# A change to a kernel

A Trainium2 kernel in raw Bass. Each change is traced through the code before it is run; then its result is given, and at the end why.

## The inputs

The reference program's inputs, by name, type and shape:

~~~text
L0_attn_x: float32 [1, 2048, 128]
L0_attn_Wq: float32 [128, 128]
L0_attn_Wk: float32 [128, 128]
L0_attn_Wv: float32 [128, 128]
L0_attn_Wqkv: float32 [384, 128]
L0_attn_bqkv: float32 [384]
L0_attn_Wop: float32 [32, 128]
L0_attn_W2: float32 [1, 32]
L0_attn_b2: float32 [1]
L0_ffn_Wqkv: float32 [6, 128, 3072]
L0_ffn_q_scale: float32 [6, 64]
L0_ffn_k_scale: float32 [6, 64]
L0_ffn_Wo: float32 [6, 1024, 128]
L0_ffn_ln_g: float32 [6, 128]
L0_ffn_ln_b: float32 [6, 128]
L0_ffn_W1: float32 [6, 128, 682]
L0_ffn_b1: float32 [6, 682]
L0_ffn_W2: float32 [6, 341, 128]
L0_ffn_b2: float32 [6, 128]
~~~

## The kernel

This version passes the check below. Parts that the changes do not touch are left out, as marked.

~~~python
from contextlib import ExitStack
import concourse.bass as bass
from concourse import mybir
F32 = mybir.dt.float32
I32 = mybir.dt.int32
BF16 = mybir.dt.bfloat16
ALU = mybir.AluOpType
ACT = mybir.ActivationFunctionType
AX = mybir.AxisListType.X
P = 128
L = 2048
D = 128
HALF = D // 2
TILES = L // P
DEPTH = 6
HEADS = 16
DH = 64
PAIRS = HEADS // 2
INNER = HEADS * DH
WIN = 32
WINS = P // WIN
SLOTS = 2 * WIN
HID = int(D * 4 * 2 / 3)
HCH = (HID + P - 1) // P
CHUNK = [min(P, HID - c * P) for c in range(HCH)]
UNITS = DEPTH * TILES
DUOS = UNITS // 2
W2T = 2 * P
PAD = WIN
EPS = 1e-5
QK_SCALE = 8.0
NEG = -1e30
MAGIC = float(0x5F3759DF - (1 << 22) - (1 << 31))
FOLD_STEP = 9
LN_PARTS = ((0, 0, 16), (1, 0, 12), (1, 12, 16), (2, 0, 4), (2, 4, 8), (2, 8, 12), (2, 12, 16))
STEPS = UNITS + 7
GH = 4
GD = D // GH
LEARNED = 32
WINDOWS = (32.0, 64.0, 128.0, 256.0)
BIG = 1e18
class Step:
    def __init__(self, s, block):
        self.s, self.block = s, block
    def on(self, lag):
        return 0 <= self.s - lag < UNITS
    def unit(self, lag):
        return self.s - lag
    def tiles(self, u):
        return self.block * UNITS + min(max(u + 1, 0), UNITS)
    def duo_on(self, lag):
        return (self.s - lag) % 2 == 0 and 0 <= (self.s - lag) // 2 < DUOS
    def duo(self, lag):
        return (self.s - lag) // 2
    def duos(self, d):
        return self.block * DUOS + min(max(d + 1, 0), DUOS)
    def roots(self, s):
        full = self.block * (UNITS + 3)
        return full + (max(s + 1, 0) if s < UNITS else UNITS + min((s - UNITS) // 2 + 1, 3))
def folded_at(st):
    if st.block or not st.on(0):
        return None
    u = st.unit(0)
    if 1 <= u <= 4:
        return 0, u - 1
    layer, phase = u // TILES + 1, u % TILES - FOLD_STEP
    return (layer, phase) if layer < DEPTH and 0 <= phase < 4 else None
def shifts(block, u):
    return block * (UNITS // 3) + u // 3 + 1 if u >= 0 else 0
def duo_col(d):
    return PAD + d % (TILES // 2) * W2T
def duo_layer(d):
    return d // (TILES // 2)
def wait(eng, sem, value):
    if value > 0:
        eng.wait_ge(sem, value)
def steps(block, body):
    for s in range(STEPS):
        body(Step(s, block))
def build(nc, x, fWqkv, fqs, fks, fWo, fg, fb, fW1, fb1, fW2, fb2,
          aWqT, aWqkvT, abqkT, abv, aWopT, aW2T, ab2,
          c_rope, c_decay, c_mask, c_ident, c_dist, out):
    vo_scr = nc.dram_tensor("vo_scr", (DEPTH, P, HEADS * D), F32, kind="Internal").ap()
    w1_scr = nc.dram_tensor("w1_scr", (DEPTH, P, 2 * HID), F32, kind="Internal").ap()
    ctx = ExitStack()
    with ctx:
        def sb(name, shape, dt=F32):
            return ctx.enter_context(nc.sbuf_tensor(name, shape, dt))
        def sem(name):
            return ctx.enter_context(nc.semaphore(name))
        x_res = sb("x_res", [P, TILES, D])
        stream = sb("stream", [P, PAD + L + 2])
        spare = sb("spare", [P, P], BF16)
# ... lines 94 to 113 left out
        ARENA = 30400
        arena = sb("arena", [P, ARENA])
        used = [0]
        def carve(n):
            a = arena[:, used[0]:used[0] + n]
            used[0] += n
            assert used[0] <= ARENA, used[0]
            return a
# ... lines 122 to 131 left out
        prob_t = carve(INNER)
        g_t = [carve(HEADS * W2T).rearrange("p (h j t) -> p h j t", h=HEADS, j=2) for _ in range(2)]
        xn = carve(W2T)
        xn_t = carve(W2T)
        gelu = carve(HCH * W2T).rearrange("p (c t) -> p c t", c=HCH)
        hid = carve(HCH * W2T).rearrange("p (c t) -> p c t", c=HCH)
        small0 = used[0]
        junk = carve(2 * P)
# ... lines 140 to 146 left out
        small1 = used[0]
        table = [carve(4 * DH) for _ in range(3)]
        f_wv, f_wo, f_wvt = carve(INNER), carve(INNER), carve(INNER)
        used[0] = stage0
        ln_scratch = carve(TILES * D)
        mask_in = hid.rearrange("p c t -> p (c t)")[:, 0:4 * SLOTS].rearrange("p (e t k) -> p e t k", e=2, t=2)
        used[0] = 0
        g_q = carve(L)
        g_k = carve(L)
        g_v = carve(L).rearrange("p (t d) -> p t d", d=D)
        g_dist = carve(L)
        g_s = [[carve(L) for _ in range(2)] for _ in range(2)]
        g_pt = [carve(L) for _ in range(GH)]
        g_mask = [[carve(L) for _ in range(2)],
                  [w_vo[:, 1].rearrange("p h n -> p (h n)"), w_qk[:, 1, :]]]
        g_relu, g_in = g_pt[0], g_pt[1]
        g_xt, g_h = g_s[0][0], g_s[0][1][:, 0:512]
        g_w = carve(D + 3 * D + LEARNED + 1)
        g_w2 = carve(GH)
        g_bqk = carve(2)
        g_bv = carve(D)
        g_b2 = carve(1)
        g_thr = carve(TILES * GH).rearrange("p (t h) -> p t h", h=GH)
        g_dx = carve(TILES)
        g_mx = carve(2 * 2 * 4).rearrange("p (b e c) -> p b e c", b=2, e=2)
        g_nm = carve(2 * 2).rearrange("p (b e) -> p b e", b=2)
        g_sum = carve(GH * 2)
        g_rs = carve(GH * 2)
        g_ot = carve(P)
        G_UNITS = TILES * GH // 2
        g_chunks, g_groups = [], []
        for n in range(G_UNITS):
            keys = L - n // 2 * P
            widths = [min(512, keys - c) for c in range(0, keys, 512)]
            first = len(g_chunks) and g_chunks[-1][-1][0] + 1
            g_chunks.append([(first + c, c, w) for c, w in enumerate(widths)])
            first = len(g_groups) and g_groups[-1][-1][0] + 1
            g_groups.append([(first + e * len(widths) + c, e, c, w) for e in range(2) for c, w in enumerate(widths)])
        ln_between = arena[:, 2 * L:3 * L]
        def ln_tile(n, t):
            if n == 2:
                c0 = (3 - t // 4) * 512 + t % 4 * D
                return g_dist[:, c0:c0 + D]
            return (ln_scratch, ln_between)[n][:, t * D:(t + 1) * D]
        A = ctx.enter_context(nc.psum_tensor("ps_a", [P, 1024], F32))
        TT = ctx.enter_context(nc.psum_tensor("ps_t", [P, 1024], F32))
        T = [TT[:, n * 512:(n + 1) * 512] for n in range(2)]
        S = ctx.enter_context(nc.psum_tensor("ps_s", [P, 1024], F32))
        H = [ctx.enter_context(nc.psum_tensor(f"ps_h{n}", [P, 512], F32)) for n in range(2)]
        def s_bank(k, e):
            return (A, S)[k % 2][:, e * 512:e * 512 + 512]
        def t_bank(gidx):
            return (T[0], T[1], H[1][:])[gidx % 3]
        def start_bank(g):
            return (T[0], T[1], S[:, 0:512], S[:, 512:1024])[g]
        def post_banks(g):
            return ((T[0], T[1]), (A[:, 0:512], A[:, 512:1024]), (T[0], T[1]), (S[:, 0:512], S[:, 512:1024]))[g]
        def ln_bank(n, g):
            return (A[:, 0:512], A[:, 512:1024], T[0], T[1])[g] if n == 1 else start_bank(g)
        (const_in, gain_in, late_in, id_in, x_in, w0_in, w1_in, w_in, g_win, zero_done, misc_done, cast_done, out_done) = map(
            sem, "const_in gain_in late_in id_in x_in w0_in w1_in w_in g_win zero_done misc_done cast_done out_done".split())
        shifted = [sem(f"shifted{n}") for n in range(3)]
        spare_done = sem("spare_done")
        start_lo, start_hi = map(sem, "start_lo start_hi".split())
        (ln_stats, ln_mv, ln_rstd, ln_norm, ln_ps, ln_lo) = map(
            sem, "ln_stats ln_mv ln_rstd ln_norm ln_ps ln_lo".split())
        post_ps, post_add, stream_in = map(sem, "post_ps post_add stream_in".split())
        fold_in, wvt_ps, wvt_sb, vo_ps, vo_sb, bias_ps, bias_sb, w1g_done, fold_out0, fold_out1 = map(
# ... lines 215 to 232 left out
        g_tps, g_pt_sb, g_ops, g_otsb, g_ops2, g_rsd, g_upd = map(
            sem, "g_tps g_pt_sb g_ops g_otsb g_ops2 g_rsd g_upd".split())
        CONST_DMAS, GAIN_DMAS, LATE_DMAS = 6, 7, 15
        G_DMAS = 7 + GH
        def weights_in(block, layer):
            return 16 * 2 * layer if block == 0 else 16 * (2 * (DEPTH - 1) + 8 + 4 * max(layer - 1, 0))
        block = ctx.enter_context(nc.Block())
        @block.sync
        def _(sp):
            for t0 in range(0, TILES, 4):
                sp.dma_start(x_res[:, t0:t0 + 4, :],
                             x[0].rearrange("(t p) d -> p t d", p=P)[:, t0:t0 + 4, :]).then_inc(x_in, 16)
            def load_fold(layer):
                sp.dma_start(f_wv, fWqkv[layer][:, 2 * INNER:3 * INNER]).then_inc(fold_in, 16)
                sp.dma_start(f_wo.rearrange("p (c n) -> p c n", c=PAIRS),
                             fWo[layer].rearrange("(c p) n -> p c n", p=P)).then_inc(fold_in, 16)
            def load_w1(layer):
                sp.dma_start(w_1[:, layer % 2, :], fW1[layer]).then_inc(w1_in, 16)
            def load_w2(layer, landed):
                sp.dma_start(w_2[:, layer % 2, :].rearrange("p (c n) -> p c n", c=HCH), fW2[layer]).then_inc(landed, 16)
            def load_qk(layer):
                sp.dma_start(w_qk[:, layer % 2, :], fWqkv[layer][:, 0:2 * INNER]).then_inc(w_in, 16)
                load_w2(layer, w_in)
            def load_folded(layer):
                sp.dma_start(w_vo[:, layer % 2].rearrange("p h n -> p (h n)"), vo_scr[layer]).then_inc(w_in, 16)
                sp.dma_start(w_1[:, layer % 2, :], w1_scr[layer]).then_inc(w_in, 16)
            def load_gain(l0, l1, landed):
                gain = qk_gain[:].rearrange("p l (a h d) -> p l a h d", a=4, h=2)
                for a, src in ((0, fqs), (2, fks)):
                    row = src.rearrange("l (h d) -> l h d", h=2)
                    sp.dma_start(qk_gain[:, l0:l1, a * DH:(a + 1) * DH], src[l0:l1].partition_broadcast(P))\
                      .then_inc(landed, 16)
                    for h in range(2):
                        sp.dma_start(gain[:, l0:l1, a + 1, h, :], row[l0:l1, 1 - h, :].partition_broadcast(P))\
                          .then_inc(landed, 16)
            sp.dma_start(ident[:], c_ident).then_inc(id_in, 16)
# ... lines 269 to 280 left out
            for c in range(HCH):
                for e in range(2):
                    sp.dma_start(b1_in[0:CHUNK[c], :, c, e],
                                 fb1[:, e * HID + c * P:e * HID + c * P + CHUNK[c]].rearrange("l k -> k l"),
                                 allow_slow_non_contiguous=True)\
                      .then_inc(late_in, 16)
            load_w2(0, late_in)
            def shift_rows(st):
                u = st.unit(0)
                here, above = x_win[u % 3], x_win[(u - 1) % 3]
                sp.wait_ge(xw_sb, st.tiles(u))
                wait(sp, mean_ps, st.tiles(u - 3))
                sp.dma_start(here[WIN:P, 0, :], here[0:P - WIN, 1, :]).then_inc(shifted[u % 3], 16)
                sp.dma_start(here[0:WIN, 0, :], above[P - WIN:P, 1, :]).then_inc(shifted[u % 3], 16)
            def store_folded(layer):
                sp.wait_ge(vo_sb, 2 * layer + 2)
                sp.wait_ge(w1g_done, layer + 1)
                sp.dma_start(vo_scr[layer], w_vo[:, layer % 2].rearrange("p h n -> p (h n)"))\
                  .then_inc(fold_out[layer % 2], 16)
                sp.dma_start(w1_scr[layer], w_1[:, layer % 2, :]).then_inc(fold_out[layer % 2], 16)
# ... lines 301 to 322 left out
            def second_stack(st):
                if not st.on(0):
                    return
                u = st.unit(0)
                shift_rows(st)
                layer, t = u // TILES + 1, u % TILES
                if 2 <= layer < DEPTH and t == 8:
                    sp.wait_ge(y2_ps, DUOS + (layer - 1) * TILES // 2)
                    load_qk(layer)
                    load_folded(layer)
# ... lines 333 to 337 left out
            for dst, src in ((g_dist, c_dist), (g_w[:, 0:D], aWqT), (g_w[:, D:4 * D], aWqkvT),
                             (g_w[:, 4 * D:4 * D + LEARNED], aWopT),
                             *((g_w[g * LEARNED:(g + 1) * LEARNED, 4 * D + LEARNED:4 * D + LEARNED + 1], aW2T)
                               for g in range(GH)),
                             (g_bqk, abqkT), (g_bv, abv.partition_broadcast(P)), (g_b2, ab2.partition_broadcast(P))):
                sp.dma_start(dst, src).then_inc(g_win, 16)
# ... lines 344 to 349 left out
            for g in range(4):
                sp.wait_ge(post_add, 4 + g + 1)
                sp.dma_start(out[0].rearrange("(t p) d -> p t d", p=P)[:, 4 * g:4 * g + 4, :],
                             x_res[:, 4 * g:4 * g + 4, :]).then_inc(out_done, 16)
            sp.wait_ge(out_done, 4 * 16)
        @block.gpsimd
        def _(pool):
            pool.memset(half_pow[:], -0.5).then_inc(misc_done, 1)
            def layer_norm_rstd(part):
                n, t0, t1 = LN_PARTS[part]
                pool.wait_ge(ln_mv, part + 1)
                pool.tensor_scalar(rstd[:, t0:t1], mv[:, t0:t1, 1], EPS, None, ALU.add).then_inc(ln_rstd, 1)
                pool.wait_ge(ln_rstd, 2 * part + 1)
                pool.tensor_tensor(rstd[:, t0:t1], rstd[:, t0:t1], half_pow[:, t0:t1], ALU.pow).then_inc(ln_rstd, 1)
            def make_table(st, u):
                wait(pool, t1_k, st.tiles(u - 3))
                wait(pool, sw_k, st.tiles(u - 3))
                if st.block == 0 and u == 4:
                    pool.wait_ge(late_in, 16 * LATE_DMAS)
                pool.tensor_tensor(table[u % 3], rope[:, u % TILES, :], qk_gain[:, u // TILES, :], ALU.mult)\
                    .then_inc(table_ready, 1)
            def body(st):
                def swap_halves(u, n, raw_s, sw_s):
                    tab = table[u % 3][:, (2 * n + 1) * DH:(2 * n + 2) * DH]
                    pool.wait_ge(table_ready, st.tiles(u))
                    pool.wait_ge(raw_s, st.tiles(u))
                    pool.tensor_tensor(swapped.rearrange("p (c d) -> p c d", d=DH),
                                       raw[n].rearrange("p (c d) -> p c d", d=DH),
                                       tab.unsqueeze(1).to_broadcast([P, HEADS, DH]), ALU.mult).then_inc(sw_s, 1)
                def add_swapped(u, n, sw_s, t1_s, add_s):
                    r = rot[n][u % 2]
                    pool.wait_ge(sw_s, st.tiles(u))
                    pool.wait_ge(t1_s, st.tiles(u))
                    pool.tensor_tensor(r, r, swapped, ALU.add).then_inc(add_s, 1)
                def normalise(u, n, add_s, rot_s):
                    r = rot[n][u % 2].rearrange("p (h d) -> p h d", d=DH)
                    pool.wait_ge(add_s, st.tiles(u))
                    pool.wait_ge(root_done, st.roots(u))
                    pool.tensor_tensor(r, r, rn[u % 2][:, n * HEADS:(n + 1) * HEADS].unsqueeze(2)
                                       .to_broadcast([P, HEADS, DH]), ALU.mult).then_inc(rot_s, 1)
# ... lines 390 to 401 left out
            def zero_blocks():
                pool.memset(arena[:, 0:zeroed], 0.0).then_inc(zero_done, 1)
# ... lines 404 to 419 left out
        def _(dve):
            def layer_norm_stats(part):
                n, t0, t1 = LN_PARTS[part]
                for t in range(t0, t1):
                    last = dve.bn_stats(stats[:, t, :], x_res[:, t, :])
                last.then_inc(ln_stats, 1)
                dve.wait_ge(ln_stats, part + 1)
                for t in range(t0, t1):
                    last = dve.bn_aggr(mv[:, t, :], stats[:, t, :])
                last.then_inc(ln_mv, 1)
            def layer_norm(part):
                n, t0, t1 = LN_PARTS[part]
                dve.wait_ge(ln_rstd, 2 * part + 2)
                dve.wait_ge(ln_mv, part + 1)
                for t in range(t0, t1):
                    done = dve.tensor_scalar(ln_tile(n, t), x_res[:, t, :], mv[:, t, 0:1],
                                             rstd[:, t:t + 1], ALU.subtract, ALU.mult)
                    if t % 4 == 3:
                        done.then_inc(ln_norm, 1)
            def post(n, g):
                dve.wait_ge(post_ps, 4 * n + g + 1)
                for h, bank in enumerate(post_banks(g)):
                    dst = x_res[:, 4 * g:4 * g + 4, h * HALF:(h + 1) * HALF]
                    last = dve.scalar_tensor_tensor(dst, bank[:, 0:4 * HALF].rearrange("p (t d) -> p t d", t=4),
                                                    0.5, dst, ALU.mult, ALU.add)
                last.then_inc(post_add, 1)
            root_steps = [0]
            def roots(st):
                s = st.unit(1)
                a, b = (0 if st.on(1) else 2 * HEADS), (2 * HEADS + 2 if st.duo_on(7) else 2 * HEADS)
                half, t, r = (H[1][:, W2T + n * 64 + a:W2T + n * 64 + b] for n in range(3))
                y, u, dst = ny[:, a:b], nu[:, a:b], rn[s % 2][:, a:b]
                def chained(op):
                    op.then_inc(root_step, 1)
                    root_steps[0] += 1
                    dve.wait_ge(root_step, root_steps[0])
                if s % 2:
                    wait(dve, y1_ps, st.duos((s - 5) // 2))
                else:
                    wait(dve, mix_ps, st.duos((s - 4) // 2))
                if st.on(1):
                    dve.wait_ge(red_q, st.tiles(s))
                    dve.wait_ge(red_k, st.tiles(s))
                    wait(dve, rot_k, st.tiles(s - 2))
                    chained(dve.tensor_scalar(H[1][:, W2T:W2T + 2 * HEADS], ss[:, 0:2 * HEADS], 1e-24, 0.5, ALU.max, ALU.mult))
                if st.duo_on(7):
                    d = st.duo(7)
                    dve.wait_ge(var_done, st.duos(d))
                    wait(dve, xn_done, st.duos(d - 1))
                    chained(dve.tensor_scalar(H[1][:, W2T + 2 * HEADS:W2T + b], ss[:, 2 * HEADS:b], EPS, 0.5, ALU.add, ALU.mult))
                chained(dve.tensor_scalar(y.bitcast(I32), half.bitcast(I32), -0.5, MAGIC, ALU.mult, ALU.add))
                chained(dve.tensor_tensor(t, half, y, ALU.mult))
# ... lines 472 to 478 left out
            def body(st):
                s3 = S[:].rearrange("p (h k) -> p h k", k=SLOTS)
                def first_part(u, n, raw_s, turned, t1_s):
                    tab = table[u % 3][:, 2 * n * DH:(2 * n + 1) * DH]
                    dve.wait_ge(raw_s, st.tiles(u))
                    dve.wait_ge(table_ready, st.tiles(u))
                    wait(dve, turned, 2 * st.tiles(u - 2))
                    dve.tensor_tensor(rot[n][u % 2].rearrange("p (h d) -> p h d", d=DH),
                                      A[:].rearrange("p (h d) -> p h d", d=DH),
                                      tab.unsqueeze(1).to_broadcast([P, HEADS, DH]), ALU.mult).then_inc(t1_s, 1)
                def sums(u, n, sq_s, red_s):
                    dve.wait_ge(sq_s, st.tiles(u))
                    dve.tensor_reduce(ss[:, n * HEADS:(n + 1) * HEADS], square[n].rearrange("p (h d) -> p h d", d=DH),
                                      AX, ALU.add).then_inc(red_s, 1)
                def hidden(d, c):
                    k = CHUNK[c]
                    dve.wait_ge(gelu_done, HCH * st.duos(d - 1) + c + 1)
                    wait(dve, y2_ps, st.duos(d - 1))
                    dve.scalar_tensor_tensor(hid[0:k, c, :], H[0][0:k, 0:W2T], b1[0:k, duo_layer(d), c, 0:1],
                                             gelu[0:k, c, :], ALU.add, ALU.mult).then_inc(hid_done, 1)
                u, even = st.unit(0), st.s % 2 == 0
# ... lines 500 to 510 left out
                if even and st.duo_on(6):
                    d = st.duo(6)
                    c0 = duo_col(d)
                    dve.wait_ge(y1_ps, st.duos(d))
                    lo, hi = stream[0:HALF, c0:c0 + W2T], stream[HALF:P, c0 + 1:c0 + 1 + W2T]
                    dve.tensor_tensor(lo, H[1][0:HALF, 0:W2T], lo, ALU.add)
                    dve.tensor_tensor(hi, H[1][HALF:P, 0:W2T], hi, ALU.add).then_inc(res1, 1)
                if st.on(2):
                    dve.wait_ge(max_done, st.tiles(v))
# ... lines 520 to 547 left out
                if st.s == UNITS + 6:
                    post(st.block, 2)
                    if st.block == 0:
                        dve.wait_ge(post_add, 3)
                        layer_norm_stats(1)
                if folded_at(st) and folded_at(st)[1] == 3:
                    fold_gain(folded_at(st)[0])
                if even and st.duo_on(8):
                    d = st.duo(8)
                    c0, b = duo_col(d), duo_layer(d)
                    dve.wait_ge(y2_ps, st.duos(d))
                    lo, hi = stream[0:HALF, c0:c0 + W2T], stream[HALF:P, c0 + 1:c0 + 1 + W2T]
                    dve.scalar_tensor_tensor(lo, H[0][0:HALF, W2T:2 * W2T], b2_col[0:HALF, b:b + 1], lo,
                                             ALU.add, ALU.add)
                    dve.scalar_tensor_tensor(hi, H[0][HALF:P, W2T:2 * W2T], b2_col[HALF:P, b:b + 1], hi,
                                             ALU.add, ALU.add).then_inc(res2, 1)
            def start(n, blk):
                for g in range(4):
                    c0 = PAD + g * 512
                    dve.wait_ge(ln_ps, 4 * n + g + 1)
                    dve.tensor_copy(stream[HALF:P, c0 + 1:c0 + 513], start_bank(g)[HALF:P, :]).then_inc(start_hi, 1)
            def fold_bias(layer):
                if layer == 0:
                    dve.wait_ge(late_in, 16 * LATE_DMAS)
                dve.wait_ge(bias_ps, layer + 1)
                hb = TT[:, 0:HCH * 2].rearrange("p (c e) -> p c e", c=HCH)
                dve.tensor_tensor(b1[:, layer, 0:2, :], hb[:, 0:2, :], b1_in[:, layer, 0:2, :], ALU.add)
                dve.tensor_tensor(b1[0:CHUNK[2], layer, 2, :], hb[0:CHUNK[2], 2, :], b1_in[0:CHUNK[2], layer, 2, :],
                                  ALU.add).then_inc(bias_sb, 1)
            def fold_gain(layer):
                dve.wait_ge(bias_ps, layer + 1)
                dve.tensor_scalar(w_1[:, layer % 2, :], w_1[:, layer % 2, :], ln_g[:, layer:layer + 1], None,
                                  ALU.mult).then_inc(w1g_done, 1)
# ... lines 581 to 583 left out
            dve.wait_ge(x_in, 64)
            layer_norm_stats(0)
            layer_norm(0)
            start(0, 0)
            dve.wait_ge(id_in, 16)
# ... lines 589 to 594 left out
            dve.wait_ge(post_add, 4)
            layer_norm_stats(2)
            dve.wait_ge(sw_k, UNITS)
            dve.wait_ge(sq_k, UNITS)
            layer_norm(1)
            layer_norm(2)
            dve.wait_ge(g_win, 16 * G_DMAS)
            dve.tensor_reduce(g_w2, ident[:].rearrange("p (g k) -> p g k", g=GH), AX, ALU.add).then_inc(g_w2_done, 1)
            dve.wait_ge(g_w2_done, 1)
            dve.tensor_scalar(g_w2, g_w2, g_w[:, 4 * D + LEARNED:4 * D + LEARNED + 1], None, ALU.mult)\
               .then_inc(g_w2_done, 1)
            def keys_and_values(g):
                cols = slice(g * 512, (g + 1) * 512)
                dve.wait_ge(g_k_ps, g + 1)
                dve.tensor_scalar(g_k[:, cols], (S[:, 512:1024], T[1])[g % 2], g_bqk[:, 1:2], None, ALU.add)\
                   .then_inc(g_k_sb, 1)
            def values(g):
                dve.wait_ge(g_v_ps, g + 1)
                dve.tensor_tensor(g_v[:, 4 * g:4 * g + 4, :],
                                  A[:, g % 2 * 512:g % 2 * 512 + 512].rearrange("p (t d) -> p t d", d=D),
                                  g_bv.unsqueeze(1).to_broadcast([P, 4, D]), ALU.add).then_inc(g_v_sb, 1)
            for g in range(4):
                dve.wait_ge(g_qin_sb, g + 1)
                dve.tensor_scalar(g_relu[:, g * 512:(g + 1) * 512], g_in[:, g * 512:(g + 1) * 512], 0.0, None, ALU.max)\
                   .then_inc(g_relu_sb, 1)
            for g in range(2):
                keys_and_values(g)
            dve.wait_ge(g_zps, 1)
            dve.tensor_scalar(g_dx.rearrange("p (g k) -> p g k", g=GH),
                              H[0][:, 0:TILES].rearrange("p (k g) -> p g k", g=GH), g_b2, None, ALU.add)\
               .then_inc(g_zc, 1)
            keys_and_values(2)
            dve.wait_ge(g_zc, 2)
            dve.tensor_scalar(g_dx, g_dx, 1.0, None, ALU.add).then_inc(g_zc, 1)
            dve.wait_ge(g_zc, 3)
            dve.reciprocal(g_dx, g_dx).then_inc(g_zc, 1)
            dve.wait_ge(g_zc, 4)
            for h in range(GH):
                last = dve.tensor_scalar(g_thr[:, :, h], g_dx, float(L), WINDOWS[h], ALU.mult, ALU.add)
            last.then_inc(g_thr_done, 1)
            dve.wait_ge(g_thr_done, 1)
            keys_and_values(3)
            def update(t):
                dve.wait_ge(g_ops2, t + 1)
                b = t % 2
                dve.reciprocal(g_rs[:, GH * b:GH * b + GH], g_sum[:, GH * b:GH * b + GH]).then_inc(g_rsd, 1)
                dve.wait_ge(g_rsd, t + 1)
                for h in range(GH):
                    c = slice(h * GD, (h + 1) * GD)
                    last = dve.scalar_tensor_tensor(x_res[:, t, c], H[0][:, W2T + h * GD:W2T + (h + 1) * GD],
                                                    g_rs[:, GH * b + h:GH * b + h + 1], x_res[:, t, c],
                                                    ALU.mult, ALU.add)
                last.then_inc(g_upd, 1)
                if t % 4 == 1 and t > 4:
                    layer_norm(2 + t // 4)
                if t % 4 == 3:
                    dve.wait_ge(g_upd, t + 1)
                    layer_norm_stats(3 + t // 4)
            def mask_rows(n, e):
                t, keys = n // 2, L - n // 2 * P
                h = n % 2 * 2 + e
                dve.tensor_scalar(g_mask[n % 2][e][:, 0:keys], g_dist[:, 0:keys], g_thr[:, t, h:h + 1], -BIG,
                                  ALU.is_gt, ALU.mult).then_inc(g_msk, 1)
            def masked_scores(n):
                b = n % 2
                last = len(g_chunks[n]) - 1
                dve.wait_ge(g_msk, 2 * n + 2)
                if n >= 2:
                    dve.wait_ge(g_tps, g_groups[n - 2][-1][0] + 1)
                for k, c, w in g_chunks[n]:
                    for e in range(2):
                        cols = slice(c * 512, c * 512 + w)
                        dve.wait_ge(g_sps, 2 * k + e + 1)
                        dve.tensor_tensor_reduce(g_s[b][e][:, cols], s_bank(k, e)[:, 0:w], g_mask[b][e][:, cols],
                                                 2.0 / float(L) ** 0.5, -3.0e38, ALU.add, ALU.max,
                                                 g_mx[:, b, e, c:c + 1]).then_inc(g_smx, 1)
                    if n + 1 < G_UNITS and 1 <= c < last:
                        mask_rows(n + 1, c - 1)
                    if c == 0 and last > 0 and n >= 4 and n % 2 == 0:
                        update((n - 4) // 2)
                dve.wait_ge(g_smx, 2 * g_chunks[n][-1][0] + 2)
                dve.tensor_reduce(g_nm[:, b, :], g_mx[:, b, :, 0:len(g_chunks[n])], AX, ALU.max, negate=True)\
                   .then_inc(g_nmx, 1)
                if last == 0 and n % 2 == 0:
                    update((n - 4) // 2)
                if n + 1 < G_UNITS:
                    for e in range(max(last - 1, 0), 2):
                        mask_rows(n + 1, e)
            mask_rows(0, 0)
            mask_rows(0, 1)
            for g in range(4):
                values(g)
            dve.wait_ge(y2_ps, DUOS)
            dve.wait_ge(fold_out[1], 32 * DEPTH // 2)
            for n in range(G_UNITS + 4):
                if n < G_UNITS:
                    masked_scores(n)
                elif n % 2 == 0:
                    update((n - 4) // 2)
            layer_norm(6)
            start(2, 1)
            steps(1, body)
            post(1, 3)
        @block.scalar
        def _(act):
            def body(st):
                def hidden(d, c):
                    k = CHUNK[c]
                    act.wait_ge(h_ps, HCH * st.duos(d - 1) + c + 1)
                    wait(act, hid_done, HCH * st.duos(d - 1))
                    act.activation(gelu[0:k, c, :], H[0][0:k, W2T:2 * W2T], ACT.Gelu,
                                   bias=b1[0:k, duo_layer(d), c, 1:2]).then_inc(gelu_done, 1)
                def keep_raw(u, n, proj_s, sw_s, sq_s, raw_s):
                    act.wait_ge(proj_s, st.tiles(u))
                    wait(act, sw_s, st.tiles(u - 1))
                    wait(act, sq_s, st.tiles(u - 1))
                    dst = raw[n].rearrange("p (c h d) -> p c h d", h=2, d=DH // 2)
                    src = A[:].rearrange("p (c h d) -> p c h d", h=2, d=DH // 2)
                    for h in range(2):
                        last = act.activation(dst[:, :, h, :], src[:, :, 1 - h, :], ACT.Copy)
                    last.then_inc(raw_s, 1)
                def squared(u, n, raw_s, red_s, sq_s):
                    wait(act, red_s, st.tiles(u - 1))
                    act.wait_ge(raw_s, st.tiles(u))
                    act.activation(square[n], raw[n], ACT.Square).then_inc(sq_s, 1)
                def queries(v, n):
                    act.wait_ge(qt_ps, 2 * st.tiles(v) - 1 + n)
                    wait(act, scores_ps, st.tiles(v - 1))
                    act.activation(q_t[:, n * 512:(n + 1) * 512], T[n], ACT.Copy).then_inc(qt_sb, 1)
                u, even = st.unit(0), st.s % 2 == 0
                if not even and st.duo_on(7):
                    d = st.duo(7)
# ... lines 727 to 744 left out
                if not even and st.duo_on(7):
                    d = st.duo(7)
                    act.wait_ge(xnt_ps, st.duos(d))
                    wait(act, h_ps, HCH * st.duos(d - 1))
                    act.activation(xn_t, H[0][:, 0:W2T], ACT.Copy).then_inc(xnt_sb, 1)
                if st.on(1):
                    queries(u - 1, 0)
# ... lines 752 to 812 left out
            def start(n, blk):
                for g in range(4):
                    c0 = PAD + g * 512
                    act.wait_ge(ln_ps, 4 * n + g + 1)
                    act.activation(stream[0:HALF, c0:c0 + 512], start_bank(g)[0:HALF, :], ACT.Copy).then_inc(start_lo, 1)
            start(0, 0)
            steps(0, body)
            def turned(g):
                act.wait_ge(ln_ps, 4 + g + 1)
                act.activation(g_xt[:, g * 512:(g + 1) * 512], ln_bank(1, g), ACT.Copy).then_inc(ln_lo, 1)
            def query_input(g):
                act.wait_ge(g_qin, g + 1)
                act.activation(g_in[:, g * 512:(g + 1) * 512], A[:, g % 2 * 512:g % 2 * 512 + 512], ACT.Copy)\
                   .then_inc(g_qin_sb, 1)
# ... lines 827 to 834 left out
            def queries(g):
                act.wait_ge(g_q_ps, g + 1)
                act.activation(g_q[:, g * 512:(g + 1) * 512], (S[:, 0:512], T[0])[g % 2], ACT.Identity,
                               bias=g_bqk[:, 0:1]).then_inc(g_q_sb, 1)
            queries(0)
            queries(1)
            act.wait_ge(g_hps, 1)
            act.activation(g_h, H[1][:], ACT.Copy).then_inc(g_hsb, 1)
            queries(2)
            act.wait_ge(g_zc, 1)
            act.activation(g_dx, g_dx, ACT.Exp, scale=-1.0).then_inc(g_zc, 1)
            queries(3)
            for n in range(G_UNITS + 2):
                if n >= 3 and n % 2 == 1:
                    t = (n - 3) // 2
                    act.wait_ge(g_ops, t + 1)
                    wait(act, g_ops2, t)
                    act.activation(g_ot, H[0][:, 0:P], ACT.Copy).then_inc(g_otsb, 1)
                if 1 <= n <= G_UNITS:
                    t, pair = (n - 1) // 2, (n - 1) % 2
                    wait(act, g_ops, t)
                    for gidx, e, c, w in g_groups[n - 1]:
                        act.wait_ge(g_tps, gidx + 1)
                        act.activation(g_pt[2 * pair + e][:, c * 512:c * 512 + w], t_bank(gidx)[:, 0:w], ACT.Copy)\
                           .then_inc(g_pt_sb, 1)
                if n < G_UNITS:
                    t = n // 2
                    act.wait_ge(g_nmx, n + 1)
                    if t >= 2:
                        act.wait_ge(g_rsd, t - 1)
                    for e in range(2):
                        h = n % 2 * 2 + e
                        row = g_s[n % 2][e][:, 0:L - t * P]
                        act.activation(row, row, ACT.Exp, bias=g_nm[:, n % 2, e:e + 1],
                                       accum_out=g_sum[:, GH * (t % 2) + h:GH * (t % 2) + h + 1]).then_inc(g_exp, 1)
            start(2, 1)
            steps(1, body)
        @block.tensor
        def _(pe):
            def ln_transposes(n, g):
                pe.wait_ge(ln_norm, 4 * n + g + 1)
                for k in range(4):
                    last = pe.transpose(ln_bank(n, g)[:, k * P:(k + 1) * P], ln_tile(n, 4 * g + k), ident[:])
                last.then_inc(ln_ps, 1)
            def turn_over(bank, n):
                for _ in range(n):
                    pe.matmul(bank, spare[:], spare[:].unsqueeze(1).to_broadcast([P, 4, P]), start=True, stop=True)
            def post(n, g):
                pe.wait_ge(res2, n * DUOS + DUOS - TILES // 2 + 2 * g + 2)
                if g == 0:
                    pe.wait_ge(mean_t, (n + 1) * UNITS)
                elif g == 1:
                    pe.wait_ge(mean_a, (n + 1) * UNITS)
                elif g == 2:
                    pe.wait_ge(post_add, 4 * n + 1)
                for k in range(4):
                    c0 = PAD + (4 * g + k) * P
                    lo, hi = post_banks(g)
                    pe.transpose(lo[:, k * HALF:(k + 1) * HALF], stream[0:HALF, c0:c0 + P], ident[0:HALF, 0:HALF])
                    last = pe.transpose(hi[:, k * HALF:(k + 1) * HALF], stream[HALF:P, c0 + 1:c0 + P + 1],
                                        ident[HALF:P, HALF:P])
                last.then_inc(post_ps, 1)
            def fold(layer, phase):
                par = layer % 2
                if phase == 0:
                    pe.wait_ge(fold_in, 32 * (layer + 1))
                    for c in range(PAIRS):
                        last = pe.transpose(TT[:, c * P:(c + 1) * P], f_wv[:, c * P:(c + 1) * P], ident[:])
                    last.then_inc(wvt_ps, 1)
                elif phase < 3:
                    pe.wait_ge(wvt_sb, layer + 1)
                    for c in range(4 * phase - 4, 4 * phase):
                        for e in range(2):
                            r = slice(e * DH, (e + 1) * DH)
                            col = e * 512 + c % 4 * D
                            last = pe.matmul(TT[:, col:col + D], f_wvt[r, c * P:(c + 1) * P],
                                             f_wo[r, c * D:(c + 1) * D], start=True, stop=True)
                    last.then_inc(vo_ps, 1)
                else:
                    pe.wait_ge(w1_in, 16 * (layer + 1))
                    if layer == 0:
                        pe.wait_ge(const_in, 16 * CONST_DMAS)
                    for c in range(HCH):
                        for e in range(2):
                            off = e * HID + c * P
                            last = pe.matmul(TT[0:CHUNK[c], c * 2 + e:c * 2 + e + 1], w_1[:, par, off:off + CHUNK[c]],
                                             ln_b[:, layer:layer + 1], start=True, stop=True)
                    last.then_inc(bias_ps, 1)
            def fold_read(layer, phase):
                if phase == 0:
                    pe.wait_ge(wvt_sb, layer + 1)
                elif phase < 3:
                    pe.wait_ge(vo_sb, 2 * layer + phase)
                else:
                    pe.wait_ge(bias_sb, layer + 1)
            def body(st):
                def transposes(src, s):
                    for n in range(2):
                        for c in range(4 * n, 4 * n + 4):
                            last = pe.transpose(T[n][:, c % 4 * P:(c % 4 + 1) * P], src[:, c * P:(c + 1) * P], ident[:])
                        last.then_inc(s, 1)
                def project(u, part, sem_out):
                    c0 = PAD + u % TILES * P
                    for n in range(2):
                        off = part * INNER + n * 512
                        last = pe.matmul(A[:, n * 512:(n + 1) * 512], stream[:, c0:c0 + P],
                                         w_qk[:, u // TILES % 2, off:off + 512], start=True, stop=True)
                    last.then_inc(sem_out, 1)
                def means(v):
                    src = prob_t.rearrange("p (h k t) -> p k h t", h=HEADS, k=2)
                    for k in range(2):
                        for w in range(WINS):
                            r = slice(w * WIN, (w + 1) * WIN)
                            dst = (A, TT)[w // 2][:, w % 2 * 512:(w % 2 + 1) * 512]
                            last = pe.matmul(dst, x_win[v % 3][r, k, :], src[r, k], start=(k == 0), stop=(k == 1))
                    last.then_inc(mean_ps, 1)
                def mixed(d, heads):
                    for h in heads:
                        last = pe.matmul(H[1][:, 0:W2T], w_vo[:, duo_layer(d) % 2, h, :],
                                         g_t[d % 2][:, h].rearrange("p j t -> p (j t)"),
                                         start=(h == 0), stop=(h == HEADS - 1))
                    return last
                def hidden(d, c):
                    k = CHUNK[c]
                    if c:
                        pe.wait_ge(hid_done, HCH * st.duos(d - 1) + c)
                    for e in range(2):
                        off = e * HID + c * P
                        last = pe.matmul(H[0][0:k, e * W2T:(e + 1) * W2T], w_1[:, duo_layer(d) % 2, off:off + k],
                                         xn_t, start=True, stop=True)
                    last.then_inc(h_ps, 1)
                u, even = st.unit(0), st.s % 2 == 0
                folded = folded_at(st)
                if st.on(0):
                    if u % TILES == 0:
                        if st.block == 0 and u == 0:
                            pe.wait_ge(w0_in, 16)
                            pe.wait_ge(stream_in, 1)
                        else:
                            pe.wait_ge(w_in, weights_in(st.block, u // TILES))
                    if u >= TILES:
# ... lines 976 to 992 left out
                if drained and not even:
                    turn_over(S[:, 0:512], 4 if st.s == UNITS + 3 else 12)
                if not even and st.s > UNITS and st.duo_on(5):
                    d = st.duo(5)
# ... lines 997 to 1033 left out
                if even and st.duo_on(6):
# ... lines 1035 to 1037 left out
                    for j in range(2):
                        c0 = duo_col(d) + j * P
                        last = pe.matmul(H[0][:, j * P:(j + 1) * P], stream[:, c0:c0 + P], center[:],
                                         start=True, stop=True)
                    last.then_inc(cen_ps, 1)
                if not even and st.duo_on(7):
# ... lines 1044 to 1057 left out
                if even and st.duo_on(8):
# ... lines 1059 to 1063 left out
                    for c in range(HCH):
                        last = pe.matmul(H[0][:, W2T:2 * W2T], w_2[0:CHUNK[c], duo_layer(d) % 2, c * D:(c + 1) * D],
                                         hid[0:CHUNK[c], c, :], start=(c == 0), stop=(c == HCH - 1))
                    last.then_inc(y2_ps, 1)
# ... lines 1068 to 1093 left out
                if st.on(1):
# ... lines 1095 to 1099 left out
                    for e in range(2):
                        for w in range(WINS):
                            g = (w + e) % WINS
                            pe.matmul(S[w * WIN:(w + 1) * WIN, e * 512:(e + 1) * 512],
                                      ident_b[g * WIN:(g + 1) * WIN, g * WIN:(g + 1) * WIN],
                                      mask[g * WIN:(g + 1) * WIN, e, min(v % TILES, 1):min(v % TILES, 1) + 1, :]
                                      .to_broadcast([WIN, 8, SLOTS]), start=True, stop=True, skip_group_check=True)
                    wait(pe, halo, st.tiles(v - 1))
                    for n in range(2):
                        pe.wait_ge(kt_sb, 2 * st.tiles(v) - 1 + n)
                        for c in range(4 * n, 4 * n + 4):
                            for w in range(WINS):
                                for e in range(2):
                                    r = slice(e * DH, (e + 1) * DH)
                                    col = e * 512 + c * SLOTS
                                    last = pe.matmul(S[w * WIN:(w + 1) * WIN, col:col + SLOTS],
                                                     q_t[r, c * P + w * WIN:c * P + (w + 1) * WIN],
                                                     k_t[v % 2][r, c, w * WIN:w * WIN + SLOTS],
                                                     start=False, stop=True, skip_group_check=True)
                    last.then_inc(scores_ps, 1)
            pe.wait_ge(id_in, 16)
# ... lines 1121 to 1127 left out
            for g in range(3):
                if g < 2:
                    pe.wait_ge(post_add, 2)
                else:
                    pe.wait_ge(post_add, 3)
                ln_transposes(1, g)
            pe.wait_ge(g_win, 16 * G_DMAS)
            for g in range(4):
# ... lines 1136 to 1139 left out
                pe.matmul(A[:, (g % 2) * 512:(g % 2) * 512 + 512], g_w[:, 0:D], g_xt[:, g * 512:(g + 1) * 512],
                          start=True, stop=True).then_inc(g_qin, 1)
            def queries_keys(g):
                cols = slice(g * 512, (g + 1) * 512)
                pe.wait_ge(g_qin_sb, g + 1)
                wait(pe, g_q_sb, g - 1)
                pe.matmul((S[:, 0:512], T[0])[g % 2], g_w[:, D:2 * D], g_in[:, cols], start=True, stop=True)\
                  .then_inc(g_q_ps, 1)
                wait(pe, g_k_sb, g - 1)
                pe.matmul((S[:, 512:1024], T[1])[g % 2], g_w[:, 2 * D:3 * D], g_in[:, cols], start=True, stop=True)\
                  .then_inc(g_k_ps, 1)
            def values(g):
                wait(pe, g_qin_sb, 4)
                wait(pe, g_v_sb, g - 1)
                for k in range(4):
                    t = 4 * g + k
                    last = pe.matmul(A[:, g % 2 * 512 + k * D:g % 2 * 512 + (k + 1) * D], g_in[:, t * P:(t + 1) * P],
                                     g_w[:, 3 * D:4 * D], start=True, stop=True)
                last.then_inc(g_v_ps, 1)
            queries_keys(0)
            queries_keys(1)
            pe.wait_ge(g_relu_sb, 4)
            for g in range(4):
                last = pe.matmul(H[1][g * LEARNED:(g + 1) * LEARNED, :], g_w[:, 4 * D:4 * D + LEARNED],
                                 g_relu[:, g * 512:(g + 1) * 512], start=True, stop=True)
            last.then_inc(g_hps, 1)
            queries_keys(2)
            pe.wait_ge(g_hsb, 1)
            pe.wait_ge(g_w2_done, 2)
            for k in range(4):
                last = pe.matmul(H[0][:, k * GH:(k + 1) * GH], g_h[:, k * P:(k + 1) * P], g_w2, start=True, stop=True)
            last.then_inc(g_zps, 1)
            queries_keys(3)
            for g in range(4):
                if g == 2:
                    turn_over(H[1][:], 8)
                values(g)
            turn_over(H[1][:], 6)
            pe.wait_ge(g_q_sb, 4)
            pe.wait_ge(g_k_sb, 4)
            pe.wait_ge(g_v_sb, 4)
            def scores(n, chunk):
                k, c, w = chunk
                t = n // 2
                wait(pe, g_smx, 2 * (k - 1))
                for e in range(2):
                    h = n % 2 * 2 + e
                    r = slice(h * GD, (h + 1) * GD)
                    pe.matmul(s_bank(k, e)[:, 0:w], g_q[r, t * P:(t + 1) * P],
                              g_k[r, t * P + c * 512:t * P + c * 512 + w], start=True, stop=True).then_inc(g_sps, 1)
            def transpose_group(n, group):
                gidx, e, c, w = group
                pe.wait_ge(g_exp, 2 * n + e + 1)
                wait(pe, g_pt_sb, gidx - 2)
                for k in range(w // P):
                    last = pe.transpose(t_bank(gidx)[:, k * P:(k + 1) * P],
                                        g_s[n % 2][e][:, c * 512 + k * P:c * 512 + (k + 1) * P], ident[:])
                last.then_inc(g_tps, 1)
            def attend(t):
                pe.wait_ge(g_pt_sb, g_groups[2 * t + 1][-1][0] + 1)
                pe.wait_ge(g_zc, 1)
                wait(pe, g_upd, t)
                for k in range(TILES - t):
                    for h in range(GH):
                        c = slice(h * GD, (h + 1) * GD)
                        last = pe.matmul(H[0][c, 0:P], g_v[:, t + k, c], g_pt[h][:, k * P:(k + 1) * P],
                                         start=(k == 0), stop=(k == TILES - t - 1), skip_group_check=True)
                last.then_inc(g_ops, 1)
            stream_of_chunks = [(n, chunk) for n in range(G_UNITS) for chunk in g_chunks[n]]
            issued = 0
            for n in range(G_UNITS + 4):
                groups = g_groups[n - 1] if 1 <= n <= G_UNITS else []
                here = g_chunks[min(n, G_UNITS - 1)][-1][0] + 1
                ahead = min(g_chunks[n - 1][-1][0] + 3 if n else 2, len(stream_of_chunks)) if n < G_UNITS else issued
                while issued < ahead:
                    scores(*stream_of_chunks[issued])
                    issued += 1
                if n >= 3 and n % 2 == 1 and (n - 3) // 2 < TILES:
                    attend((n - 3) // 2)
                if n >= 4 and n % 2 == 0:
                    t = (n - 4) // 2
                    pe.wait_ge(g_otsb, t + 1)
                    wait(pe, g_upd, t)
                    pe.transpose(H[0][:, W2T:W2T + P], g_ot, ident[:]).then_inc(g_ops2, 1)
                for i in range(0, len(groups), 2):
                    for group in groups[i:i + 2]:
                        transpose_group(n - 1, group)
                    if issued < here:
                        scores(*stream_of_chunks[issued])
                        issued += 1
                while issued < here:
                    scores(*stream_of_chunks[issued])
                    issued += 1
            pe.wait_ge(g_pt_sb, g_groups[-1][-1][0] + 1)
            pe.wait_ge(g_smx, 2 * g_chunks[-1][-1][0] + 2)
            for g in range(4):
                ln_transposes(2, g)
            pe.wait_ge(zero_done, 2)
            steps(1, body)
            post(1, 3)
def constants():
# ... lines 1241 to 1252 left out
    decay = np.tile(base ** (P // (WIN // 2)), 4).astype(np.float32)[:, None]
# ... lines 1254 to 1261 left out
def kernel(**inputs):
# ... lines 1263 to 1279 left out
    args = {k: nc.dram_tensor(k, v.shape, mybir.dt.from_np(v.dtype), kind="ExternalInput").ap()
            for k, v in arrays.items()}
    out = nc.dram_tensor("out", (1, L, D), F32, kind="ExternalOutput").ap()
# ... lines 1283 to 1286 left out
~~~

## The check

Each version is built for the chip and then run in the instruction-level simulator with its race detector on. The run must end, and the outputs must be finite and agree with the reference within bounds. A version can fail by a data race, a semaphore race, a deadlock, NaN or inf, wrong values, a read of memory that it has not written, or a refusal by the build. The simulator fills memory that was never written with NaN and refuses most reads of bytes that still belong to an earlier tile.

## Change 1, to the kernel above

~~~diff
--- before.py
+++ after.py
@@ -32,7 +32,8 @@
 NEG = -1e30
 MAGIC = float(0x5F3759DF - (1 << 22) - (1 << 31))
 FOLD_STEP = 9
-LN_PARTS = ((0, 0, 16), (1, 0, 12), (1, 12, 16), (2, 0, 4), (2, 4, 8), (2, 8, 12), (2, 12, 16))
+LN_PARTS = ((0, 0, 16), (1, 0, 12), (1, 12, 16), (2, 0, 4), (2, 12, 16), (2, 4, 8), (2, 8, 12))
+G_ORDER = [t for k in range(TILES // 2) for t in (k, TILES - 1 - k)]
 STEPS = UNITS + 7
 GH = 4
 GD = D // GH
@@ -176,7 +177,7 @@
         G_UNITS = TILES * GH // 2
         g_chunks, g_groups = [], []
         for n in range(G_UNITS):
-            keys = L - n // 2 * P
+            keys = L - G_ORDER[n // 2] * P
             widths = [min(512, keys - c) for c in range(0, keys, 512)]
             first = len(g_chunks) and g_chunks[-1][-1][0] + 1
             g_chunks.append([(first + c, c, w) for c, w in enumerate(widths)])
@@ -636,23 +637,23 @@
             keys_and_values(3)
             def update(t):
                 dve.wait_ge(g_ops2, t + 1)
-                b = t % 2
+                b, tile = t % 2, G_ORDER[t]
                 dve.reciprocal(g_rs[:, GH * b:GH * b + GH], g_sum[:, GH * b:GH * b + GH]).then_inc(g_rsd, 1)
                 dve.wait_ge(g_rsd, t + 1)
                 for h in range(GH):
                     c = slice(h * GD, (h + 1) * GD)
-                    last = dve.scalar_tensor_tensor(x_res[:, t, c], H[0][:, W2T + h * GD:W2T + (h + 1) * GD],
-                                                    g_rs[:, GH * b + h:GH * b + h + 1], x_res[:, t, c],
+                    last = dve.scalar_tensor_tensor(x_res[:, tile, c], H[0][:, W2T + h * GD:W2T + (h + 1) * GD],
+                                                    g_rs[:, GH * b + h:GH * b + h + 1], x_res[:, tile, c],
                                                     ALU.mult, ALU.add)
                 last.then_inc(g_upd, 1)
-                if t % 4 == 1 and t > 4:
-                    layer_norm(2 + t // 4)
-                if t % 4 == 3:
+                if t in (9, 11):
+                    layer_norm(3 + (t - 9) // 2)
+                if t in (6, 7, 14, 15):
                     dve.wait_ge(g_upd, t + 1)
-                    layer_norm_stats(3 + t // 4)
+                    layer_norm_stats(3 + (6, 7, 14, 15).index(t))
             def mask_rows(n, e):
-                t, keys = n // 2, L - n // 2 * P
-                h = n % 2 * 2 + e
+                t = G_ORDER[n // 2]
+                keys, h = L - t * P, n % 2 * 2 + e
                 dve.tensor_scalar(g_mask[n % 2][e][:, 0:keys], g_dist[:, 0:keys], g_thr[:, t, h:h + 1], -BIG,
                                   ALU.is_gt, ALU.mult).then_inc(g_msk, 1)
             def masked_scores(n):
@@ -691,6 +692,7 @@
                     masked_scores(n)
                 elif n % 2 == 0:
                     update((n - 4) // 2)
+            layer_norm(5)
             layer_norm(6)
             start(2, 1)
             steps(1, body)
@@ -864,7 +866,7 @@
                         act.wait_ge(g_rsd, t - 1)
                     for e in range(2):
                         h = n % 2 * 2 + e
-                        row = g_s[n % 2][e][:, 0:L - t * P]
+                        row = g_s[n % 2][e][:, 0:L - G_ORDER[t] * P]
                         act.activation(row, row, ACT.Exp, bias=g_nm[:, n % 2, e:e + 1],
                                        accum_out=g_sum[:, GH * (t % 2) + h:GH * (t % 2) + h + 1]).then_inc(g_exp, 1)
             start(2, 1)
@@ -872,7 +874,7 @@
         @block.tensor
         def _(pe):
             def ln_transposes(n, g):
-                pe.wait_ge(ln_norm, 4 * n + g + 1)
+                pe.wait_ge(ln_norm, 4 * n + ((1, 3, 4, 4)[g] if n == 2 else g + 1))
                 for k in range(4):
                     last = pe.transpose(ln_bank(n, g)[:, k * P:(k + 1) * P], ln_tile(n, 4 * g + k), ident[:])
                 last.then_inc(ln_ps, 1)
@@ -1180,7 +1182,7 @@
             pe.wait_ge(g_v_sb, 4)
             def scores(n, chunk):
                 k, c, w = chunk
-                t = n // 2
+                t = G_ORDER[n // 2]
                 wait(pe, g_smx, 2 * (k - 1))
                 for e in range(2):
                     h = n % 2 * 2 + e
@@ -1199,11 +1201,12 @@
                 pe.wait_ge(g_pt_sb, g_groups[2 * t + 1][-1][0] + 1)
                 pe.wait_ge(g_zc, 1)
                 wait(pe, g_upd, t)
-                for k in range(TILES - t):
+                tile = G_ORDER[t]
+                for k in range(TILES - tile):
                     for h in range(GH):
                         c = slice(h * GD, (h + 1) * GD)
-                        last = pe.matmul(H[0][c, 0:P], g_v[:, t + k, c], g_pt[h][:, k * P:(k + 1) * P],
-                                         start=(k == 0), stop=(k == TILES - t - 1), skip_group_check=True)
+                        last = pe.matmul(H[0][c, 0:P], g_v[:, tile + k, c], g_pt[h][:, k * P:(k + 1) * P],
+                                         start=(k == 0), stop=(k == TILES - tile - 1), skip_group_check=True)
                 last.then_inc(g_ops, 1)
             stream_of_chunks = [(n, chunk) for n in range(G_UNITS) for chunk in g_chunks[n]]
             issued = 0
~~~

### Trace

1. The diff, in order.
 - `LN_PARTS`: parts 4, 5, 6 become tiles 12–15, 4–7, 8–11. `G_ORDER` is new: 0,15,1,14,2,13,3,12,4,11,5,10,6,9,7,8.
 - `g_chunks`/`g_groups`: `keys` comes from `G_ORDER[n // 2]`.
 - `update(t)`: `x_res` goes by `tile`. Norms move to t = 9, 11 and stats to t = 6, 7, 14, 15.
 - `mask_rows`: tile and `keys` come from the order.
 - The DVE tail gains `layer_norm(5)`.
 - ACT's Exp row width goes by the order.
 - `ln_transposes` waits `ln_norm` at 8 + (1,3,4,4).
 - `scores` and `attend` index q, k and v through the order.

2. Shapes. Unit n has tile G_ORDER[n//2].
 - n = 0, 1: tile 0, 2048 keys, 4 chunks each (0–7).
 - n = 2, 3: tile 15, 128 keys, one chunk each (8, 9).
 - n = 4: tile 1, 1920 keys, 4 chunks (10–13).
 - n = 30, 31: tile 8, 1024 keys, 2 chunks.

 `scores`, `masked_scores`, Exp, `transpose_group` and `attend` use one width per unit. For tile 15, `attend` runs k = 0 with start and stop both true and reads `g_v[:, 15, c]`, which is in range.

3. Does PE's prefetch stall on the short units? At n = 2, `ahead` = 7 + 3 = 10, so chunks 8 and 9 are issued. Chunk 9 waits `g_smx` ≥ 16, which is chunks 0–7 done. `masked_scores(2)` waits for unit 0's transposes, issued at PE's n = 1. At n = 3, chunk 10 waits `g_smx` ≥ 18, which needs only chunk 8. No cycle shows here.

4. Mask production: does each unit still get both masks? With last = 3, c = 1 and 2 make e = 0 and 1. With last = 0, `range(max(last - 1, 0), 2)` makes both. `g_msk` reaches 2n + 2 before each wait.

5. When is `update` called? In `masked_scores`, two unchanged lines decide: `if c == 0 and last > 0 and n >= 4 and n % 2 == 0:` and `if last == 0 and n % 2 == 0:`. The second has no lower bound on n. Before the change, last = 0 first occurred at tile 12, n = 24. Now n = 2 is tile 15 with last = 0, so DVE calls `update((2 - 4) // 2)`, that is `update(-1)`.

6. `update(-1)` by hand.
 - `dve.wait_ge(g_ops2, t + 1)` asks for 0 and holds nothing.
 - b = -1 % 2 = 1 and tile = G_ORDER[-1] = 8.
 - The reciprocal reads `g_sum[:, 4:8]`, writes `g_rs[:, 4:8]` and increments `g_rsd`.
 - `dve.wait_ge(g_rsd, t + 1)` also asks for 0.
 - Four `scalar_tensor_tensor` take `g_rs[:, 4:8]` as per-partition scalars and add a product of `H[0][:, 256:384]` into `x_res[:, 8, :]`.
 - `g_upd` rises to 1.

7. Is the reciprocal's read ordered with the writer of `g_sum[:, 4:8]`? The writer is ACT's Exp for t = 1: n = 2 writes column 4 and n = 3 column 5. For n = 2 ACT waits `g_nmx` ≥ 3, which the DVE reduce just before `update(-1)` raises. The `g_rsd` wait applies only for t ≥ 2. From that increment, ACT may write column 4 while DVE reads columns 4:8. Neither waits for the other. This is a data race.

8. The reciprocal's result is also read by the next DVE instructions with no effective wait. The Trainium skill's VectorE page says a same-engine read-after-write of a `[P,1]` scalar operand needs a semaphore and that the DRAIN does not make it safe. A wait for 0 supplies nothing, so this is a second unordered pair.

9. Could the read of `g_sum` fail as unwritten memory first? Its carve offset is 14·2048 + 545 + 4 + 2 + 128 + 1 + 64 + 16 + 16 + 4 = 29452, in the shared arena of 30400. Block 0's carves (`f_wv`, `f_wo`, `f_wvt` last) may have written those columns, but some carve lines are left out. The bytes could be stale finite data or NaN; this stays open.

10. Later effects. `g_rsd` and `g_upd` now run one high. `update(0)` waits `g_rsd` ≥ 1, already met by the stray increment, so its scalars are unprotected too. `attend(1)` waits `g_upd` ≥ 1, which no longer proves that `update(0)` finished. Tile 8 of `x_res` also receives a spurious addend.

11. The moved norms. Stats at t = 6 follow tiles 0–3, and at t = 7 tiles 12–15. At t = 14 tiles 4–7 are complete, and at t = 15 tiles 8–11. Counts for `ln_norm`: group 0 is 1, group 3 is 2, group 1 is 3, group 2 is 4. Waiting (1,3,4,4) is sufficient.

12. Where do those norms write? `ln_tile(2, t)` uses `c0 = (3 - t // 4) * 512 + ...`, so tiles 12–15 land in `g_dist[:, 0:512]`. `layer_norm(4)` runs inside `update(11)`, in `masked_scores(26)`. Masks for n = 28–31 (tiles 7 and 8) are made afterwards from `g_dist[:, 0:1152]` and `g_dist[:, 0:1024]`. They read normalised activations in place of distances, which gives wrong values on every schedule. Part 3 at t = 9 writes columns 1536–2047; the widest later unit is tile 6 with 1280 keys, so that one is harmless.

13. Weighing. Two faults are certain: the stray `update(-1)` at n = 2, and the overwritten `g_dist` from n = 26 on. The first is met far earlier and leaves unordered accesses: ACT's accumulator write against DVE's reciprocal, and the reciprocal against its own consumers. The race detector should report it before any output is compared. NaN or an unwritten read at `g_sum` is the main alternative, and wrong values would follow otherwise. The forecast is a data race.

Verdict before the run: it fails with a data race (chance of passing: 2 in 100).

### Result

The version failed with a data race.

~~~text
RaceCondition: Single-core race (core 0)
READ(arena) without proper synchronization with prior op WRITE(arena) which is DVE instruction #2530, but this READ is only synchronized with DVE instructions through #2528.
Prior Instruction I-11241 : DVE Reciprocal wait:S[g_ops2]>=0 out=[dt.float32@arena_set+29464:[[30400, 128], [1, 4]]] in=[dt.float32@arena_set+29456:[[30400, 128], [1, 4]]]  update:S[g_rsd]++1
Current Instruction I-11243 : DVE TensorScalarPtr wait:S[g_rsd]>=0 out=[dt.float32@x_res_set+1024:[[2048, 128], [1, 32]]] in=[dt.float32@ps_h0_set+256:[[512, 128], [1, 32]], dt.float32@arena_set+29464:[[30400, 128], [1, 1]], dt.float32@x_res_set+1024:[[2048, 128], [1, 32]]] op0=AluOpType.mult reverse0=False op1=AluOpType.add reverse1=False apply_transpose=False is_tensor_scalar_addr=False is_scalar_tensor_tensor=True is_tensor_tensor_scan=False negate_second_output=False 
~~~

## Trying a fix

Step 8 found it: Reciprocal I-11241 writes `g_rs[:, 4:8]` at arena+29464, I-11243 reads it, and both waits ask for 0. Steps 5 and 6 give the call, `update(-1)`. Bound it by `n >= 4`; for step 12, hold `layer_norm(4)` until the last mask exists.

~~~diff
--- before.py
+++ after.py
@@ -647,6 +647,6 @@
                                                     ALU.mult, ALU.add)
                 last.then_inc(g_upd, 1)
-                if t in (9, 11):
-                    layer_norm(3 + (t - 9) // 2)
+                if t == 9:
+                    layer_norm(3)
                 if t in (6, 7, 14, 15):
                     dve.wait_ge(g_upd, t + 1)
@@ -677,5 +677,5 @@
                 dve.tensor_reduce(g_nm[:, b, :], g_mx[:, b, :, 0:len(g_chunks[n])], AX, ALU.max, negate=True)\
                    .then_inc(g_nmx, 1)
-                if last == 0 and n % 2 == 0:
+                if last == 0 and n >= 4 and n % 2 == 0:
                     update((n - 4) // 2)
                 if n + 1 < G_UNITS:
@@ -693,4 +693,5 @@
                 elif n % 2 == 0:
                     update((n - 4) // 2)
+            layer_norm(4)
             layer_norm(5)
             layer_norm(6)
~~~

Every even n from 4 to 34 now calls `update` once, for t = 0 to 15, so `g_rsd` and `g_upd` count correctly. Part 4 overwrites `g_dist[:, 0:512]` only after the last mask, and the order of `ln_norm` increments stays 3, 4, 5, 6, which PE's thresholds expect. The waits close no cycle in the printed code. The left-out Pool and load lines may rest on the old tile order; that is the main remaining risk. Chance of passing: 83 in 100.

The patched version passed the check.

The run confirms that no fault the check sees remains, though not on a chip, where the patched version was not run. It cures both faults: the stray call is gone, and `g_dist[:, 0:512]` stays whole until the last mask. The new tile order is kept. Given up is the overlap of the norm of tiles 12–15 with the attention loop. No run tested the `layer_norm(4)` hunks alone. The forecast's remark on Pool and load lines guessed at left-out code.

## Why change 1 failed

The deciding rule is on the Trainium skill's VectorE page: DRAIN does not make a same-engine read-after-write safe, and a `[P,1]` statistic used as a scalar was measured stale without a semaphore. A chip would be harmed as well. Before the change, `last` was first 0 at tile 12, n = 24, which gives `update(10)` and a real wait for 11; late single-chunk tiles protected the unbounded test.

The trace in hindsight. Steps 5, 6 and 8 decided it; step 8 holds the reported pair. Step 7 is false in "n = 2 writes column 4 and n = 3 column 5": with `h = n % 2 * 2 + e`, n = 2 writes columns 4 and 5, n = 3 columns 6 and 7. Its race with ACT still holds in the code, though the message does not name it.

Step 12 omits n = 27, whose masks also follow `update(11)`. Its wrong values "on every schedule" rest on `c_dist`, whose contents are left out, and no run showed them.

Step 9's doubt about NaN was not what the check met first; its offset 29452 for `g_sum` agrees with the reciprocal's input, four columns on.

To carry over. When loop units are reordered so that a short one comes early, recheck each condition that relied on short units coming last, and compute the index and wait values it yields there. A wait that asks for 0 orders nothing.
